# Idle matmuls on the PE ahead of the front and of layer one, and a new layout and schedule for the late layer-one weight loads

A Trainium2 kernel in raw Bass, reviewed for correctness before it was run.

## The reference

~~~python
import numpy as np
import jax
import jax.numpy as jnp
def _softmax(x, axis=-1):
    return jax.nn.softmax(x, axis=axis)
def _gelu(x):
    return jax.nn.gelu(x, approximate=True)
def _silu(x):
    return jax.nn.silu(x)
def _sigmoid(x):
    return jax.nn.sigmoid(x)
def _layernorm(x, axis=-1, eps=1e-05):
    m = jnp.mean(x, axis=axis, keepdims=True)
    v = jnp.var(x, axis=axis, keepdims=True)
    return (x - m) / jnp.sqrt(v + eps)
def _scatter_add(tgt, idx, src, axis=0):
    return tgt.at[idx].add(src)
def _segment_sum(src, seg, n):
    return jax.ops.segment_sum(src, seg, n)
kernel_name = 'mk_prb_d2_jaxref_r8_2960ca'
def setup_inputs(seed: int=0):
    np.random.seed(seed)
    _w = jnp.asarray
    def _L0_attn_setup():
        import jax, jax.numpy as jnp
        import numpy as np
        BATCH, SEQ, HIDDEN = (2, 512, 512)
        HEADS, HEAD_DIM, BLOCK = (32, 128, 32)
        LAYER_IDX, N_LAYERS = (1, 32)
        EPS = 1e-05
        def _decays():
            base = 1.0 / 2.0 ** (8.0 / HEADS)
            exponent = jnp.arange(HEADS, dtype=jnp.float32) + 1.0
            factor = 1.0 - LAYER_IDX / (N_LAYERS - 1 + 1e-05) + 1e-05
            slope = (base ** exponent * factor)[:, None, None]
            r = jnp.arange(BLOCK, dtype=jnp.float32) + 1.0
            q_decay = jnp.exp(-slope * r[:, None])
            k_decay = jnp.exp(-slope * (BLOCK - r)[:, None])
            diff = r[:, None] - r[None, :]
            diag = slope[None] * diff[None, None]
            diag = jnp.where(diag >= 0, -diag, -jnp.inf)
            diag_decay = jnp.exp(diag)
            block_decay = jnp.exp(-slope * BLOCK)
            return (q_decay, k_decay, diag_decay, block_decay)
        key = jax.random.key(seed)
        ks = jax.random.split(key, 5)
        s = 0.02
        return {'hidden_states': jax.random.normal(ks[0], (BATCH, SEQ, HIDDEN), jnp.float32), 'qkv_w': jax.random.normal(ks[1], (3 * HEADS * HEAD_DIM, HIDDEN), jnp.float32) * s, 'out_w': jax.random.normal(ks[2], (HIDDEN, HEADS * HEAD_DIM), jnp.float32) * s, 'gate_w': jax.random.normal(ks[3], (HEADS * HEAD_DIM, HIDDEN), jnp.float32) * s, 'norm_w': jnp.ones((HEADS * HEAD_DIM,), jnp.float32)}
    _L0_attn_in = _L0_attn_setup()
    def _L0_ffn_setup():
        import jax, jax.numpy as jnp
        import numpy as np
        DIM = 512
        INTER = 128
        E = 16
        GROUPS = 4
        LIM = 2
        K = 2
        SHARED_INTER = 2 * INTER
        SCALE = 1.0
        key = jax.random.key(seed)
        ks = jax.random.split(key, 16)
        def n(k, shape, s=0.02):
            return jax.random.normal(k, shape, jnp.float32) * s
        return {'x': jax.random.normal(ks[0], (1, 256, DIM), jnp.float32), 'router_w': n(ks[1], (DIM, E)), 'router_b': n(ks[2], (E,)), 'router_bias': n(ks[3], (E,), 1.0), 'ew1': n(ks[4], (E, DIM, INTER)), 'eb1': n(ks[5], (E, INTER)), 'ew2': n(ks[6], (E, DIM, INTER)), 'eb2': n(ks[7], (E, INTER)), 'ew3': n(ks[8], (E, INTER, DIM)), 'eb3': n(ks[9], (E, DIM)), 'sw1': n(ks[10], (DIM, SHARED_INTER)), 'sb1': n(ks[11], (SHARED_INTER,)), 'sw2': n(ks[12], (DIM, SHARED_INTER)), 'sb2': n(ks[13], (SHARED_INTER,)), 'sw3': n(ks[14], (SHARED_INTER, DIM)), 'sb3': n(ks[15], (DIM,))}
    _L0_ffn_in = _L0_ffn_setup()
    def _L1_attn_setup():
        import jax, jax.numpy as jnp
        import numpy as np
        H = 512
        D = H // 4
        key = jax.random.key(seed)
        k1, k2, k3, k4, k5 = jax.random.split(key, 5)
        x = jax.random.normal(k1, (4, 512, H), dtype=jnp.float32)
        s_in = 1.0 / np.sqrt(H)
        Wqkv = jax.random.normal(k2, (H, 3 * D), dtype=jnp.float32) * s_in
        bqkv = jax.random.normal(k3, (3 * D,), dtype=jnp.float32) * 0.01
        Wo = jax.random.normal(k4, (D, H), dtype=jnp.float32) * (1.0 / np.sqrt(D))
        bo = jax.random.normal(k5, (H,), dtype=jnp.float32) * 0.01
        return {'x': x, 'Wqkv': Wqkv, 'bqkv': bqkv, 'Wo': Wo, 'bo': bo}
    _L1_attn_in = _L1_attn_setup()
    def _L1_ffn_setup():
        import jax, jax.numpy as jnp
        import numpy as np
        BATCH, SEQ, D = (2, 256, 512)
        K, TOPK, RANK = (64, 16, 16)
        ALPHA = 32.0
        SCALING = ALPHA / RANK
        key = jax.random.key(seed)
        k1, k2, k3, k4 = jax.random.split(key, 4)
        x = jax.random.normal(k1, (BATCH, SEQ, D), dtype=jnp.float32)
        A = jax.random.normal(k2, (K, RANK, D), dtype=jnp.float32) * 0.02
        B = jax.random.normal(k3, (K, D, RANK), dtype=jnp.float32) * 0.02
        Wr = jax.random.normal(k4, (K, D), dtype=jnp.float32) * 0.02
        return {'x': x, 'A': A, 'B': B, 'Wr': Wr}
    _L1_ffn_in = _L1_ffn_setup()
    _d = {'L0_attn_hidden_states': _L0_attn_in['hidden_states'], 'L0_attn_qkv_w': _L0_attn_in['qkv_w'], 'L0_attn_out_w': _L0_attn_in['out_w'], 'L0_attn_gate_w': _L0_attn_in['gate_w'], 'L0_attn_norm_w': _L0_attn_in['norm_w'], 'L0_ffn_router_w': _L0_ffn_in['router_w'], 'L0_ffn_router_b': _L0_ffn_in['router_b'], 'L0_ffn_router_bias': _L0_ffn_in['router_bias'], 'L0_ffn_ew1': _L0_ffn_in['ew1'], 'L0_ffn_eb1': _L0_ffn_in['eb1'], 'L0_ffn_ew2': _L0_ffn_in['ew2'], 'L0_ffn_eb2': _L0_ffn_in['eb2'], 'L0_ffn_ew3': _L0_ffn_in['ew3'], 'L0_ffn_eb3': _L0_ffn_in['eb3'], 'L0_ffn_sw1': _L0_ffn_in['sw1'], 'L0_ffn_sb1': _L0_ffn_in['sb1'], 'L0_ffn_sw2': _L0_ffn_in['sw2'], 'L0_ffn_sb2': _L0_ffn_in['sb2'], 'L0_ffn_sw3': _L0_ffn_in['sw3'], 'L0_ffn_sb3': _L0_ffn_in['sb3'], 'L1_attn_Wqkv': _L1_attn_in['Wqkv'], 'L1_attn_bqkv': _L1_attn_in['bqkv'], 'L1_attn_Wo': _L1_attn_in['Wo'], 'L1_attn_bo': _L1_attn_in['bo'], 'L1_ffn_A': _L1_ffn_in['A'], 'L1_ffn_B': _L1_ffn_in['B'], 'L1_ffn_Wr': _L1_ffn_in['Wr']}
    _x0 = _d['L0_attn_hidden_states']
    _d['L0_attn_hidden_states'] = jax.random.normal(jax.random.fold_in(jax.random.key(seed), 1), (8, 256, 512), dtype=_x0.dtype)
    del _x0
    return _d
def reference(L0_attn_hidden_states, L0_attn_qkv_w, L0_attn_out_w, L0_attn_gate_w, L0_attn_norm_w, L0_ffn_router_w, L0_ffn_router_b, L0_ffn_router_bias, L0_ffn_ew1, L0_ffn_eb1, L0_ffn_ew2, L0_ffn_eb2, L0_ffn_ew3, L0_ffn_eb3, L0_ffn_sw1, L0_ffn_sb1, L0_ffn_sw2, L0_ffn_sb2, L0_ffn_sw3, L0_ffn_sb3, L1_attn_Wqkv, L1_attn_bqkv, L1_attn_Wo, L1_attn_bo, L1_ffn_A, L1_ffn_B, L1_ffn_Wr):
    def _L0_attn_ref(hidden_states, qkv_w, out_w, gate_w, norm_w):
        import jax, jax.numpy as jnp
        import numpy as np
        BATCH, SEQ, HIDDEN = (2, 512, 512)
        HEADS, HEAD_DIM, BLOCK = (32, 128, 32)
        LAYER_IDX, N_LAYERS = (1, 32)
        EPS = 1e-05
        def _decays():
            base = 1.0 / 2.0 ** (8.0 / HEADS)
            exponent = jnp.arange(HEADS, dtype=jnp.float32) + 1.0
            factor = 1.0 - LAYER_IDX / (N_LAYERS - 1 + 1e-05) + 1e-05
            slope = (base ** exponent * factor)[:, None, None]
            r = jnp.arange(BLOCK, dtype=jnp.float32) + 1.0
            q_decay = jnp.exp(-slope * r[:, None])
            k_decay = jnp.exp(-slope * (BLOCK - r)[:, None])
            diff = r[:, None] - r[None, :]
            diag = slope[None] * diff[None, None]
            diag = jnp.where(diag >= 0, -diag, -jnp.inf)
            diag_decay = jnp.exp(diag)
            block_decay = jnp.exp(-slope * BLOCK)
            return (q_decay, k_decay, diag_decay, block_decay)
        b, s, _ = hidden_states.shape
        h, d, bs = (HEADS, HEAD_DIM, BLOCK)
        nb = s // bs
        q_decay, k_decay, diag_decay, block_decay = _decays()
        qkv = jax.nn.silu(hidden_states @ qkv_w.T)
        qkv = qkv.reshape(b, s, h, 3, d)
        q = jnp.moveaxis(qkv[:, :, :, 0], 2, 1)
        k = jnp.moveaxis(qkv[:, :, :, 1], 2, 1)
        v = jnp.moveaxis(qkv[:, :, :, 2], 2, 1)
        def to_blocks(x):
            return jnp.moveaxis(x.reshape(b, h, nb, bs, d), 2, 0)
        qb, kb, vb = (to_blocks(q), to_blocks(k), to_blocks(v))
        def step(kv, blk):
            cq, ck, cv = blk
            scores = jnp.einsum('bhnd,bhmd->bhnm', cq, ck) * diag_decay
            intra = jnp.einsum('bhnm,bhmd->bhnd', scores, cv)
            inter = jnp.einsum('bhnd,bhde->bhne', cq * q_decay, kv)
            kv_next = kv * block_decay + jnp.einsum('bhnd,bhne->bhde', ck * k_decay, cv)
            return (kv_next, intra + inter)
        kv0 = jnp.zeros((b, h, d, d), hidden_states.dtype)
        _, out_blocks = jax.lax.scan(step, kv0, (qb, kb, vb))
        attn = jnp.moveaxis(out_blocks, 0, 2)
        attn = attn.reshape(b, h, s, d).transpose(0, 2, 1, 3).reshape(b, s, h * d)
        xf = attn.astype(jnp.float32)
        xf = xf * jax.lax.rsqrt(jnp.mean(xf * xf, axis=-1, keepdims=True) + EPS)
        normed = norm_w * xf.astype(attn.dtype)
        gate = jax.nn.sigmoid(hidden_states @ gate_w.T)
        return gate * normed @ out_w.T
    def _L0_ffn_ref(x, router_w, router_b, router_bias, ew1, eb1, ew2, eb2, ew3, eb3, sw1, sb1, sw2, sb2, sw3, sb3):
        import jax, jax.numpy as jnp
        import numpy as np
        DIM = 512
        INTER = 128
        E = 16
        GROUPS = 4
        LIM = 2
        K = 2
        SHARED_INTER = 2 * INTER
        SCALE = 1.0
        shape = x.shape
        xt = x.reshape(-1, DIM)
        T = xt.shape[0]
        logits = xt @ router_w + router_b
        scores = jax.nn.softmax(logits.astype(jnp.float32), axis=-1) + router_bias
        g = scores.reshape(T, GROUPS, E // GROUPS)
        _, gidx = jax.lax.top_k(g.max(axis=-1), LIM)
        keep = jnp.zeros((T, GROUPS), bool).at[jnp.arange(T)[:, None], gidx].set(True)
        masked = jnp.where(keep[:, :, None], g, -jnp.inf).reshape(T, E)
        _, idx = jax.lax.top_k(masked, K)
        vals = (jnp.take_along_axis(scores, idx, axis=1) * SCALE).astype(x.dtype)
        gate = jnp.zeros((T, E), x.dtype).at[jnp.arange(T)[:, None], idx].add(vals)
        def step(y, p):
            w1, b1, w2, b2, w3, b3, ge = p
            h = jax.nn.silu(xt @ w1 + b1) * (xt @ w2 + b2)
            return (y + ge[:, None] * (h @ w3 + b3), None)
        y, _ = jax.lax.scan(step, jnp.zeros_like(xt), (ew1, eb1, ew2, eb2, ew3, eb3, gate.T))
        z = jax.nn.silu(xt @ sw1 + sb1) * (xt @ sw2 + sb2) @ sw3 + sb3
        return (y + z).reshape(shape)
    def _L1_attn_ref(x, Wqkv, bqkv, Wo, bo):
        import jax, jax.numpy as jnp
        import numpy as np
        H = 512
        D = H // 4
        B, S, C = x.shape
        d = C // 4
        qkv = jnp.einsum('bsc,cf->bsf', x, Wqkv) + bqkv
        qkv = qkv.reshape(B, S, 3, d)
        q, k, v = (qkv[:, :, 0], qkv[:, :, 1], qkv[:, :, 2])
        scale = 1.0 / jnp.sqrt(jnp.float32(d)).astype(x.dtype)
        attn = jnp.einsum('bqd,bkd->bqk', q, k) * scale
        attn = jax.nn.softmax(attn, axis=-1)
        out = jnp.einsum('bqk,bkd->bqd', attn, v)
        return jnp.einsum('bqd,dc->bqc', out, Wo) + bo
    def _L1_ffn_ref(x, A, B, Wr):
        import jax, jax.numpy as jnp
        import numpy as np
        BATCH, SEQ, D = (2, 256, 512)
        K, TOPK, RANK = (64, 16, 16)
        ALPHA = 32.0
        SCALING = ALPHA / RANK
        prefix = x.shape[:-1]
        xf = x.reshape(-1, x.shape[-1])
        N = xf.shape[0]
        scores = xf @ Wr.T
        top_vals, top_idx = jax.lax.top_k(scores, TOPK)
        gates = jax.nn.softmax(top_vals, axis=-1)
        G = jnp.zeros((N, K), xf.dtype).at[jnp.arange(N)[:, None], top_idx].set(gates)
        h = jnp.einsum('nd,krd->nkr', xf, A)
        out = jnp.einsum('nkr,kdr->nd', h * G[:, :, None], B)
        return (out * SCALING).reshape(*prefix, -1)
    x = L0_attn_hidden_states
    xn = _layernorm(x, axis=-1)
    x = x + _L0_attn_ref(xn, L0_attn_qkv_w, L0_attn_out_w, L0_attn_gate_w, L0_attn_norm_w) + _L0_ffn_ref(xn, L0_ffn_router_w, L0_ffn_router_b, L0_ffn_router_bias, L0_ffn_ew1, L0_ffn_eb1, L0_ffn_ew2, L0_ffn_eb2, L0_ffn_ew3, L0_ffn_eb3, L0_ffn_sw1, L0_ffn_sb1, L0_ffn_sw2, L0_ffn_sb2, L0_ffn_sw3, L0_ffn_sb3)
    xn = _layernorm(x, axis=-1)
    x = x + _L1_attn_ref(xn, L1_attn_Wqkv, L1_attn_bqkv, L1_attn_Wo, L1_attn_bo) + _L1_ffn_ref(xn, L1_ffn_A, L1_ffn_B, L1_ffn_Wr)
    return x
_drawn_inputs = setup_inputs
def setup_inputs(seed=0):
    import zlib
    import numpy as np
    out = dict(_drawn_inputs(seed))
    spreads = {'L0_attn_norm_w': (1.0, 0.2)}
    factors = {'L0_ffn_router_w': 8.0,
     'L0_ffn_router_b': 188.473,
     'L0_ffn_eb1': 8.0,
     'L0_ffn_eb2': 8.0,
     'L0_ffn_sb1': 34.896,
     'L0_ffn_sb2': 34.097,
     'L0_ffn_sb3': 2.806,
     'L1_attn_bqkv': 6.473,
     'L1_attn_bo': 7.254,
     'L1_ffn_A': 3.648,
     'L1_ffn_B': 3.499,
     'L1_ffn_Wr': 4.041}
    for name, (base, spread) in spreads.items():
        noise = np.random.default_rng([zlib.crc32(name.encode()), seed]).standard_normal(out[name].shape)
        drawn = base * np.exp(spread * noise) if base else spread * noise
        out[name] = jnp.asarray(drawn.astype(out[name].dtype))
    for name, factor in factors.items():
        out[name] = (out[name] * factor).astype(out[name].dtype)
    return out
~~~

## The kernel before

This version passed the check below.

Parts that the change does not touch are left out, as marked.

~~~python
import math
from contextlib import ExitStack
import numpy as np
import concourse.bass as bass
from concourse import mybir
F32 = mybir.dt.float32
F32R = mybir.dt.float32r
I32 = mybir.dt.int32
ALU = mybir.AluOpType
ACT = mybir.ActivationFunctionType
AX_X = mybir.AxisListType.X
P = 128
B, S, D = 8, 256, 512
T = B * S
NT = T // P
KC = D // P
GT = 512
NG = T // GT
TPG = GT // P
EPS = 1e-5
H, DH = 32, 128
NP_ = H // 2
SEC = KC * P
NSEC = 6
WCOLS = NSEC * SEC + 2 * SEC
OCOLS = 2 * D
MC = S + P
GROWS = 3 * 32
E, INTER, GROUPS = 16, 128, 4
K1, RANK = 64, 16
NR = K1 * RANK // P
NEG = -3.0e38
L_R = 3 * SEC
L_O = L_R + KC * K1
L_A = L_O + D
L_B = L_A + NR * SEC
L_USED = L_B + NR * D
SLOT_T = 256
CHOSEN = 2
NTILES = E + (CHOSEN * T - E) // SLOT_T
SLOTS = NTILES * SLOT_T
PIECE_A, PIECE = 2 * P, 192
PIECES_A = NR * SEC // PIECE_A
PIECES = PIECES_A + L_A // PIECE
L_ALL = L_USED
LATE_COLS, EARLY = D, 4
STEP = next(n for n in range(9, NTILES) if math.gcd(n, NTILES) == 1)
BACK = pow(STEP, -1, NTILES)
ROUND = 1.5 * 2.0 ** 23
NTHR = T // SLOT_T
C_TRI, C_ONES, C_EARLY, C_THR, C_TILE = 0, P, 2 * P, 2 * P + E * E, 2 * P + E * E + NTHR
C_ALL = C_TILE + NTILES
LINE, HOME = 1024, 256
def at_home(at):
    return at + (HOME - at) % LINE
# ... lines 56 to 61 left out
        self.eng.wait_ge(self.sem, self.n)
def rsqrt(v, a_sem, n, chain, var, root, rstd):
    v.wait_ge(a_sem, n)
    chain.link(v.reciprocal(rstd, root))
    chain.link(v.tensor_tensor(rstd, rstd, var, ALU.mult))
    chain.link(v.tensor_tensor(root, root, rstd, ALU.add))
    chain.link(v.tensor_scalar(root, root, 0.5, None, ALU.mult))
    chain.link(v.reciprocal(rstd, root))
def three_passes(pe, out, parts, start, stop):
    n = len(parts)
    for i, (wh, wl, mh, ml) in enumerate(parts):
        pe.matmul(out, wh, mh, start=start and i == 0, stop=False, skip_group_check=True)
        pe.matmul(out, wh, ml, start=False, stop=False, skip_group_check=True)
        ins = pe.matmul(out, wl, mh, start=False, stop=stop and i == n - 1, skip_group_check=True)
    return ins
def two_layers(nc, x, w_pairs, o_pairs, decay, norm_w, router_w, router_rows, route_consts, token_ids, zeros, shared_w,
               shared_o, shared_b, ex, b3, l1_w, b_qkv, b_o, sel, ident_in, out):
    x_tiles = x.rearrange("b (s p) d -> (b s) p d", p=P)
    out_tiles = out.rearrange("b (s p) d -> (b s) p d", p=P)
    xn_dram = nc.dram_tensor("xn_rows", (T, D), F32, kind="Internal").ap()
    x1_dram = nc.dram_tensor("x1_rows", (HT, D), F32, kind="Internal").ap()
    token_slots = nc.dram_tensor("token_slots", (SLOTS, 1), I32, kind="Internal").ap()
    y_slots = nc.dram_tensor("y_slots", (SLOTS, D), F32, kind="Internal").ap()
    with ExitStack() as top:
        ident = top.enter_context(nc.sbuf_tensor("ident", [P, P], F32))
        slot_of = top.enter_context(nc.sbuf_tensor("slot_of", [P, CHOSEN, NT], I32))
        gate_of = top.enter_context(nc.sbuf_tensor("gate_of", [P, CHOSEN, NT], F32))
        expert_of = top.enter_context(nc.sbuf_tensor("expert_of", [P, NTILES], I32))
        token_at = top.enter_context(nc.sbuf_tensor("token_at", [P, SLOTS // P], I32))
        acc_at = -(-nc.sbuf_base // 32) * 32
        acc = top.enter_context(nc.sbuf_tensor("acc", [P, NT, D], F32))
        assert acc_at % LINE == HOME
        table_in = top.enter_context(nc.semaphore("token_table_in"))
        w1_at = at_home(nc.sbuf_top - 2 * 4 * L_ALL - LINE + 1)
        w1h, w1l = (nc.alloc_sbuf_tensor_at(f"l1_w{c}", [P, L_ALL], F32R, offset=w1_at + 4 * L_ALL * i)
                    for i, c in enumerate("hl"))
        w1_late = nc.alloc_sbuf_tensor_at("l1_w_late", [P, L_USED - L_B], F32, offset=w1_at + 4 * (L_ALL + L_B))
        experts_in = (ex, l1_w, xn_dram, y_slots, ident, expert_of, token_at, table_in, w1h, w1l)
        layer_one_in = (w1h, w1l, w1_late, l1_w, b_qkv, b_o, ident, acc, slot_of, gate_of, y_slots, out_tiles)
        with ExitStack() as ctx:
            attention(nc, ctx, x_tiles, xn_dram, x1_dram, token_slots, w_pairs, o_pairs, decay, norm_w, router_w,
                      router_rows, route_consts, token_ids, zeros, shared_w, shared_o, shared_b, b3, ident_in,
                      ident, acc, acc_at, slot_of, gate_of, expert_of, token_at, table_in, experts_in, layer_one_in)
class Routing:
    def __init__(self, logits, rows, consts, work, small, sem):
# ... lines 107 to 155 left out
    def mask_groups(self, v):
# ... lines 157 to 166 left out
        c.link(v.tensor_tensor(by_group[1], by_group[1], spread, ALU.add))
    def masks(self, v, done):
        c = self.chain
        mark = self.cmp[0][:, 0:NT * E].rearrange("p (t e) -> p t e", e=E)
        self.largest(self.lg, self.m0, mark, E)
        c.link(v.scalar_tensor_tensor(self.lg, self.m0, NEG, self.lg, ALU.mult, ALU.add))
        self.largest(self.lg, self.m1, mark, E)
        v.tensor_tensor(self.lg, self.m0, self.m1, ALU.add).then_inc(done, 1)
        v.wait_ge(done, 1)
    def running(self, v, cur, other, step, length):
        while step < length:
# ... lines 178 to 256 left out
FACTORS = {1: (A11, B11), 2: (A12, B21), 3: (S4, B22), 4: (A22, T4), 5: (S1, T1), 6: (S2, T2), 7: (S3, T3)}
BANK = {1: 0, 2: 0, 5: 2, 3: 2, 6: 1, 7: 1, 4: 1}
ORDER = (1, 5, 6, 2, 7, 3, 4)
WBLK = 2 * P
WSEC = 7 * WBLK
RAW = 2 * SEC
HT = T // 2
HTILES = HT // P
UNITS = NP_
TOTAL = {"pe_p": 456, "pe_s": 128, "pe_av": 64, "pe_out": 136, "pe_sums": 1, "a_c": 388, "a_sq": 64,
# ... lines 267 to 270 left out
GROUP_OF = ((0, 0), (1, 0), (0, 2), (1, 2))
PIECE_N, SCORE_N = (1, 2, 5, 7), (3, 4, 6, 8)
class Round:
    SPLIT = {"front0": {"v": 2, "q": 6, "k": 10, "g": 14}, "front1": {"q": 4, "k": 8, "v": 10, "g": 14},
# ... lines 275 to 277 left out
    SUMMED = {"front0": {"q": 4, "k": 8, "g": 12}, "front1": {"q": 4, "k": 8, "g": 12}, "first": {"q": 4, "k": 8},
              "second": {"g": 4, "q": 8, "k": 12}, "even": {"g": 4, "v0": 8, "v1": 12, "q": 16, "k": 20},
              "odd": {"g": 4, "q": 8, "k": 12}}
    READY = {"second": (-4, 0, 6, 8), "even": (-4, 0, 6, 14), "odd": (-4, 0, 6), "end": (-4, 0)}
    PLACE = {"front0": {"q": 0, "k": 1, "g": 2, "v": 3}, "front1": {"q": 0, "k": 1, "g": 2, "v": 3},
# ... lines 283 to 325 left out
FRONT = [Round(f"front{h}") for h in range(2)]
FIRST, SECOND, END = (Round(k) for k in ("first", "second", "end"))
def zero(n):
    return isinstance(n, int) and n == 0
def attention(nc, ctx, x_tiles, xn_dram, x1_dram, token_slots, w_pairs, o_pairs, decay, norm_w, router_w,
# ... lines 331 to 333 left out
    def sb(name, shape, dt=F32):
        return ctx.enter_context(nc.sbuf_tensor(name, shape, dt))
    def sem(name):
        return ctx.enter_context(nc.semaphore(name))
# ... lines 338 to 396 left out
    def piece(place, i):
        return slice(place * WSEC + i * GT, place * WSEC + min((i + 1) * GT, WSEC))
    def add_up(pool, place, done, n):
        blk = [w_in[:, place * WSEC + i * WBLK:place * WSEC + (i + 1) * WBLK] for i in range(7)]
        pool.tensor_tensor(blk[S3], blk[A11], blk[S1], ALU.subtract).then_inc(done, 1)
        pool.wait_ge(done, n + 1)
        pool.tensor_tensor(blk[S1], blk[S1], blk[A22], ALU.add).then_inc(done, 1)
        pool.wait_ge(done, n + 2)
        pool.tensor_tensor(blk[S2], blk[S1], blk[A11], ALU.subtract).then_inc(done, 1)
        pool.wait_ge(done, n + 3)
        pool.tensor_tensor(blk[S4], blk[A12], blk[S2], ALU.subtract).then_inc(done, 1)
    def pair_section(p, j):
        cols = w_pairs[p]
# ... lines 410 to 416 left out
    class Blocks:
# ... lines 418 to 445 left out
        def sums(self, eng):
            at, done, n = self.at, x_sum, 4 * self.m
            eng.wait_ge(x_pe_xt, 16 * self.m + 8)
            eng.tensor_tensor(at[T1], at[B12], at[B11], ALU.subtract).then_inc(done, 1)
            eng.wait_ge(done, n + 1)
            eng.tensor_tensor(at[T3], at[B22], at[B12], ALU.subtract).then_inc(done, 1)
            eng.wait_ge(done, n + 2)
            eng.tensor_tensor(at[T2], at[B22], at[T1], ALU.subtract).then_inc(done, 1)
            eng.wait_ge(done, n + 3)
            eng.tensor_tensor(at[T4], at[B21], at[T2], ALU.subtract).then_inc(done, 1)
        def route(self, pe, t, bank):
            pe.wait_ge(x_v_xl, 16 * self.m + 16)
# ... lines 458 to 513 left out
    with ExitStack() as inner:
        ps = [inner.enter_context(nc.psum_tensor(f"bank{i}", [P, GT], F32)) for i in range(8)]
        pj, sc, ot, op = ps[0:3], ps[3:5], ps[5], ps[6:8]
        x_pe_xt, x_a_xh, x_v_xl, x_sum, x_pe_rt, x_a_rt, x_pe_lg, x_v_lg = (
            sem(f"x_{n}") for n in ("pe_xt", "a_xh", "v_xl", "sum", "pe_rt", "a_rt", "pe_lg", "v_lg"))
# ... lines 519 to 538 left out
        p_comb, p_sq, x_fin, w_lo = (sem(n) for n in ("p_comb", "p_sq", "x_fin", "w_lo"))
        blocks = [Blocks(0, ps[3:8], [gT[:, 0, :], early_sums[0][:], gT[:, 1, :], early_sums[1][:]]),
                  Blocks(1, sc + [pj[0], pj[2]])]
        dma_rows = [sem(f"dma_rows{g}") for g in range(2)]
        def bring(sp, r, what, src):
            place = r.place(what)
            to = w_in[:, place * WSEC:place * WSEC + RAW]
            if what == "g":
                to = to.rearrange("q (t c) -> q t c", t=2)
            sp.dma_start(to, src).then_inc(dma_w[place], 16)
        def bring_values(sp, r, k):
            place = r.place(f"v{k}")
            for t in range(2):
                at = place * WSEC + t * 2 * WBLK
                to = w_in[:, at:at + 2 * WBLK].rearrange("q (f c) -> q f c", f=2)
                sp.dma_start(to, values_part(r.m, t, k)).then_inc(dma_w[place], 16)
        def front():
            first = [Normed(g, ms[:, 0, 64 * g:64 * g + 64]) for g in range(2)]
            s_x = [[sem(f"dma_x0_{t}") for t in range(TPG)], sem("dma_x1")]
            s_id, s_small = sem("dma_ident"), sem("dma_small")
            r_raw = yf[:, 0:KC * E].rearrange("p (k e) -> p k e", k=KC)
            def sync(sp):
                for t in range(TPG):
                    sp.dma_start(rows[t], x_tiles[t]).then_inc(s_x[0][t], 16)
                sp.dma_start(ident[:], ident_in).then_inc(s_id, 16)
                bring(sp, FRONT[0], "v", pair_section(0, "v"))
                for t in range(TPG, HTILES):
                    sp.dma_start(rows[t], x_tiles[t]).then_inc(s_x[1], 16)
                sp.dma_start(yf[:, 0:KC * E], router_w).then_inc(s_small, 16)
                for j in range(2):
                    bring(sp, FRONT[0], "qk"[j], pair_section(0, j))
                sp.dma_start(nw[:], norm_w).then_inc(s_small, 16)
                sp.dma_start(sbias, shared_b).then_inc(s_small, 16)
                for g in range(2):
                    sp.wait_ge(ln_xn, g + 1)
                    sp.wait_ge(ln_xa, g + 1)
                    for t in range(g * TPG, (g + 1) * TPG):
                        sp.dma_start(xn_dram[t * P:(t + 1) * P, :], rows[t]).then_inc(dma_xn, 16)
                for g in range(2):
                    for t in range(TPG):
                        sp.dma_start(now[:, g * TPG + t, :], x_tiles[HTILES + g * TPG + t]).then_inc(s_later[g], 16)
                bring(sp, FRONT[0], "g", pair_section(0, 2))
                sp.dma_start(token_slots.rearrange("(c n) o -> c (n o)", c=P // 8),
                             zeros.rearrange("(c n) -> c n", c=P // 8)).then_inc(dma_z, 16)
                sp.wait_ge(dma_xn, 16 * HTILES)
            def tensor(pe):
                pe.wait_ge(s_id, 16)
                pe.wait_ge(ln_xn, 1)
                pe.wait_ge(ln_xa, 1)
                for n in range(4):
                    blocks[0].transpose(pe, n)
            def scalar(a):
                first[0].roots(a)
                first[0].scale_rest(a, rows[0:TPG])
                for i in range(2):
                    if i == 0:
                        a.wait_ge(dma_w[3], 16)
                    a.copy(wh[:, piece(3, i)], w_in[:, piece(3, i)]).then_inc(w_hi, 1)
                for n in range(4):
                    blocks[0].high(a, n)
                section_high(a, "q", 0)
                first[1].roots(a)
# ... lines 601 to 609 left out
                first[0].statistics(v, rows[0:TPG], arrived=s_x[0])
                first[0].scale_two(v, rows[0:TPG])
                v.wait_ge(s_x[1], 16 * TPG)
                for t in range(2):
                    v.bn_stats(first[1].stat[:, t, :], rows[TPG + t])
                for n in range(4):
                    blocks[0].low(v, n)
                first[1].statistics(v, rows[TPG:HTILES], 2)
                first[1].scale_two(v, rows[TPG:HTILES])
                for n in range(4, 8):
                    blocks[0].low(v, n)
                blocks[0].sums(v)
                for n in range(8, 16):
                    blocks[0].low(v, n)
            def gpsimd(pool):
                pool.memset(ones, 1.0)
                pool.wait_ge(ln_xn, 1)
                for i in range(2):
                    cols = piece(3, i)
                    pool.wait_ge(w_hi, i + 1)
                    pool.tensor_tensor(wl[:, cols], w_in[:, cols], wh[:, cols].bitcast(F32), ALU.subtract).then_inc(w_lo, 1)
                pool.wait_ge(dma_w[0], 16)
                add_up(pool, 0, p_comb, 0)
                pool.wait_ge(ln_xn, 2)
                pool.wait_ge(dma_w[1], 16)
                add_up(pool, 1, p_comb, 4)
                pool.wait_ge(s_small, 48)
                pool.tensor_scalar(nw[:], nw[:], 0.5, None, ALU.mult).then_inc(p_rw, 1)
                pool.tensor_copy(rwh[:], r_raw).then_inc(p_rw, 1)
                pool.wait_ge(p_rw, 2)
                pool.tensor_tensor(rwl[:], r_raw, rwh[:].bitcast(F32), ALU.subtract).then_inc(p_rw, 1)
# ... lines 641 to 648 left out
        def half(h):
# ... lines 650 to 652 left out
            if last:
# ... lines 654 to 661 left out
                b3s = wh[0:GROWS, 2 * WSEC + RAW:2 * WSEC + RAW + D]
                experts = routed_experts(nc, sem, xh_at, ps, *experts_in, w_at,
                                         lambda eng: wait(eng, pe_p, product_n(END, 1, 4)))
                layer1 = layer_one(nc, sem, xh_at, ps, *layer_one_in, experts["stored"], experts["late"])
            else:
                refill = blocks[1]
# ... lines 668 to 680 left out
            V_ORDER = (0, 3, 2, 1)
# ... lines 682 to 689 left out
            def taken_n(r, what, j):
                if r.end:
                    return r.takes + ("ab", "t5", "a", "c").index(what) + 4 * j + 1
                if what == "v":
                    if r.first and j in early:
# ... lines 695 to 1118 left out
            def scalar(a):
# ... lines 1120 to 1127 left out
                def take(r, j, what):
# ... lines 1129 to 1142 left out
                    if what == "t5":
# ... lines 1144 to 1148 left out
                        if j and r.end:
                            wait(a, v_sh, 1)
                        a.copy(t5[:], pj[2][:]).then_inc(a_c, 1)
                        return
                    if what in "ec" and j == 0 and not r.first and not r.end:
# ... lines 1154 to 1430 left out
            def vector(v):
# ... lines 1432 to 1467 left out
                def summed(r, j, what):
                    if what == "c":
                        wait(v, pe_p, product_n(r, j, 6))
                        wait(v, a_c, taken_n(r, "t5", j))
                        v.tensor_tensor(pj[2][:], pj[1][:], t5[:], ALU.add).then_inc(v_c, 1)
                    else:
                        wait(v, pe_p, product_n(r, j, 7))
                        v.tensor_tensor(t5[:], pj[1][:], t5[:], ALU.add).then_inc(v_c, 1)
                def gated(u, g):
                    wait(v, pe_av, 4 * u + g + 1)
# ... lines 1478 to 1872 left out
        with nc.Block() as block:
# ... lines 1874 to 1890 left out
            def _(pool):
                for part in parts:
                    part["gpsimd"](pool)
def routed_experts(nc, new_sem, at, ps, ex, l1_w, xn_dram, y_slots, ident, expert_of, token_at, table_in, w1h, w1l,
                   blocks_end, blocks_used):
    end = at
# ... lines 1897 to 1931 left out
    def all_steps(eng, run, cut=None):
# ... lines 1933 to 1945 left out
        for r in range(last, (NTILES + 1) // 2):
            for b in range(2):
                run(r, b)
    def tile(r, b, ahead, n=NTILES):
        r, b = r + (b + ahead) // 2, (b + ahead) % 2
        i = r * 2 + b
# ... lines 1952 to 1968 left out
    def sync(sp):
# ... lines 1970 to 1979 left out
        def load_piece(i, b, a_first):
# ... lines 1981 to 1983 left out
            n = PIECE_A if of_a(i, a_first) else PIECE
            sp.dma_start(l1raw[b][:, 0:n], l1_w[:, piece(i, a_first)]).then_inc(dma_l1[b], 16)
        def lead():
            blocks_used(sp)
            load12(0, 0)
            load3(0, 0)
        def run(r, b, a_first=True):
# ... lines 1991 to 1997 left out
            if is_tile and isinstance(i, int) and i == NTILES - 1:
                for k, done in enumerate((a_y, v_y)):
                    sp.wait_ge(done, i + 1)
                    sp.dma_start(y_tiles[i][:, k:k + 1, :], yb[n][:, k:k + 1, :]).then_inc(dma_y[n], 16)
            elif is_tile:
# ... lines 2003 to 2123 left out
    def gpsimd(pool):
# ... lines 2125 to 2141 left out
        def run(r, b, a_first=True):
# ... lines 2143 to 2152 left out
            if is_tile:
                gather(n)
            is_3, i3, _, n3 = tile(r, b, 1)
            if is_3:
                pool.wait_ge(a_hi3, i3 + 1)
# ... lines 2158 to 2162 left out
def layer_one(nc, new_sem, at, ps, w1h, w1l, w1_late, l1_w, b_qkv, b_o, ident, acc, slot_of, gate_of, y_slots, out_tiles,
# ... lines 2164 to 2172 left out
    wq, wr, wo, wb = ((w1h[:, a:b], w1l[:, a:b])
                          for a, b in ((0, L_R), (L_R, L_O), (L_O, L_A), (L_B, L_USED)))
    stage = sb("l1_stage", [P, TPG, D])
    pr = sb("l1_p", [P, TPG, S])
# ... lines 2177 to 2201 left out
    rstd = sb("l1_rstd", [P, TPG])
    mx = sb("l1_mx", [P, TPG])
    sm = sb("l1_sum", [P, TPG])
    unused = sb("l1_unused", [P, 1])
    assert end <= at_home(nc.sbuf_top - 2 * 4 * L_ALL - LINE + 1)
    mb, hb, ob = ps[0:2], ps[2:4], ps[4:8]
    dma_c = sem("l1_dma_c")
    SCALE = float(np.float32(1.0) / np.sqrt(np.float32(DH)))
    names = ("pe_h", "pe_m", "pe_out", "a_qkv", "a_vt", "a_st", "a_exp", "a_rexp", "a_gh", "a_pt", "a_oh", "a_hh",
             "v_chain", "v_r", "v_nm", "v_max", "v_prob", "v_g", "v_ol", "v_hf", "v_hl", "v_fin",
             "v_var", "a_root", "v_xn", "a_xh", "v_xl", "p_bo", "v_comb", "dma_out")
    q = {n: sem(f"l1_{n}") for n in names}
    dma_y = [[sem(f"l1_dma_y{i}_{t}") for t in range(TPG)] for i in range(CHOSEN)]
    dma_bo = sem("l1_dma_bo")
    by_rank = [w[:, L_A:L_B].rearrange("p (k r m) -> p r k m", k=KC, r=NR) for w in (w1h, w1l)]
    by_gate = l1_w[:, L_B:L_USED].rearrange("(b r) (a d) -> r a b d", r=RANK, d=D)
    dma_late, a_late, lo_late = late
    dma_rest = sem("l1_dma_rest")
    late_cols = [(slice(L_B + k * LATE_COLS, L_B + (k + 1) * LATE_COLS), slice(k * LATE_COLS, (k + 1) * LATE_COLS))
                 for k in range(NR)]
    def rows_of(g, i, t):
        if i:
            return pt[t - 2][:] if t >= 2 else pr[:, 2 * t:2 * t + 2, :].rearrange("p a s -> p (a s)")
        return stage[:, t, :]
    events = []
    for g in range(NG + 1):
        mix = [[("hid", g - 1, j), ("mix", g - 1, j)] if g else [] for j in range(NR)]
        if g:
            mix[1] = mix[1][1:]
            mix[0] = mix[0][1:] if g == 1 else [("hid", g - 1, 1)] + mix[0][1:]
        if g == 0:
# ... lines 2233 to 2252 left out
    QKV = (2, 0, 1)
    h_fill, h_taken, m_fill, m_taken = {}, [], {}, []
    for what, g, i in events:
        if what in ("qkv", "part", "hid"):
            h_fill[what, g, i] = len(h_taken)
            h_taken.append({"part": (q["a_qkv"], i + 1), "qkv": (q["a_qkv"], 3 * g + (i + 1) % 3 + 4),
                            "hid": (q["v_hf"], NR * g + i + 1)}[what])
        if what not in ("qkv", "part", "hid", "mix") and what not in quiet:
            m_fill[what, g, i] = len(m_taken)
# ... lines 2262 to 2269 left out
    def tensor(pe):
# ... lines 2271 to 2275 left out
        def outputs(g, i):
            pe.wait_ge(q["v_hl"], NR * g + i + 1)
            if g == 0:
                pe.wait_ge(lo_late, PIECES + i + 1)
            c = slice(i * D, (i + 1) * D)
            for t in range(TPG):
                m = slice(t * P, (t + 1) * P)
                ins = three_passes(pe, ob[t][:], [(hh[i % 2][:, m], hl[i % 2][:, m], wb[0][:, c], wb[1][:, c])],
                                   False, i == NR - 1)
                if i == NR - 1:
                    ins.then_inc(q["pe_out"], 1)
        def attended(g, first, last):
            pe.wait_ge(q["v_ol"], g + 1)
            for t in range(first, last):
                if g:
                    pe.wait_ge(q["v_fin"], TPG * (g - 1) + t + 1)
                tt = slice(t * P, (t + 1) * P)
                three_passes(pe, ob[t][:], [(oh[:, tt], ol[:, tt], wo[0], wo[1])], True, False)
        for what, g, i in events:
            if what in quiet:
                continue
            if what == "part":
                bank = fill(hb, h_fill, h_taken, (what, g, i))
                s0 = i // 3 * S
                for half in range(2):
                    if i % 3 == 0:
                        pe.wait_ge(q["v_xl"], 2 * (i // 3) + half + 1)
                    parts = []
                    for k in (2 * half, 2 * half + 1):
                        c = slice(i % 3 * SEC + k * P, i % 3 * SEC + (k + 1) * P)
                        parts.append((wq[0][:, c], wq[1][:, c], xh[0][:, k, s0:s0 + S], xl[0][:, k, s0:s0 + S]))
                    ins = three_passes(pe, bank[:, 0:S], parts, half == 0, half == 1)
                ins.then_inc(q["pe_h"], 1)
                continue
# ... lines 2310 to 2327 left out
            if what == "mix":
                if i == 0:
                    attended(g, 0, TPG)
                else:
                    outputs(g, i - 1)
                if i == NR - 1:
                    outputs(g, i)
                continue
            bank = fill(mb, m_fill, m_taken, (what, g, i))
            if what == "scores_t":
                parts = [(wr[0][:, k * K1:(k + 1) * K1], wr[1][:, k * K1:(k + 1) * K1], xh[g % 2][:, k, :],
                          xl[g % 2][:, k, :]) for k in range(KC)]
                ins = three_passes(pe, bank[0:K1, :], parts, True, True)
            elif what == "route":
                pe.wait_ge(q["a_st"], g + 1)
                for t in range(TPG):
                    ins = pe.transpose(bank[:, t * K1:(t + 1) * K1], st[:, t * P:(t + 1) * P], ident[0:K1, 0:K1])
            elif what == "xt":
                if g == 0:
# ... lines 2347 to 2349 left out
                for t in range(TPG):
                    tile, k = (i // 2 * 2 + t % 2, i % 2 * 2 + t // 2) if g == 0 else (t, i)
                    ins = pe.transpose(bank[:, t * P:(t + 1) * P], stage[:, tile, k * P:(k + 1) * P], ident[:])
            elif what == "vt":
                pe.wait_ge(q["a_qkv"], 3 * g + 4 if g else 6)
                for t in range(TPG):
                    ins = pe.transpose(bank[:, t * P:(t + 1) * P], qkv[:, 2, t * P:(t + 1) * P], ident[:])
            elif what == "score":
                if g == i == 0:
# ... lines 2359 to 2364 left out
            elif what == "gates":
                pe.wait_ge(q["v_g"], g + 1)
                for t in range(TPG):
                    ins = pe.transpose(bank[:, t * P:(t + 1) * P], gg[:, t, :, :].rearrange("p k c -> p (k c)"),
                                       ident[:])
            elif what == "probs":
                pe.wait_ge(q["v_prob"], 2 * g + i + 1)
                for kt in range(2):
                    for t in range(2):
                        ins = pe.transpose(bank[:, kt * S + t * P:kt * S + (t + 1) * P],
                                           pr[:, 2 * i + t, kt * P:(kt + 1) * P], ident[:])
            elif what == "attend":
                pe.wait_ge(q["a_pt"], 2 * g + 2)
                for b in range(2):
                    for kt in range(2):
                        ins = pe.matmul(bank[:, b * S:(b + 1) * S], vt[:, 2 * b + kt, :],
                                        pt[b][:, kt * S:(kt + 1) * S], start=kt == 0, stop=kt == 1)
            ins.then_inc(q["pe_m"], 1)
    def scalar(a):
        def late_high(k):
            cols, src = late_cols[k]
            if k == 0:
                a.wait_ge(dma_late, 16 * ((PIECES + 1) // 2 + 2 * EARLY))
            if k == EARLY:
                a.wait_ge(dma_rest, 32 * (NR - EARLY))
            a.copy(w1h[:, cols], w1_late[:, src]).then_inc(a_late, 1)
        for k in range(EARLY):
            late_high(k)
        for what, g, i in events:
            if what == ("norm" if g else "stats"):
                n = g + 2 if g else i + 1
                t2 = slice(0, TPG) if g else slice(2 * i, 2 * i + 2)
                a.wait_ge(q["v_var"], n)
                a.activation(root[:, t2], var[:, t2], ACT.Sqrt).then_inc(q["a_root"], 1)
                if n == 2:
                    a.activation(unused[:], ident[:, 0:1], ACT.Exp)
            if (what, i) == ("top", 0):
                a.wait_ge(q["v_nm"], g + 1)
                for t in range(TPG):
                    ins = a.activation(gates[:, t, :], sr[:, t, :], ACT.Exp, bias=nm[:, t:t + 1])
                ins.then_inc(q["a_rexp"], 1)
            if what in quiet or what in ("route", "hid"):
                continue
# ... lines 2408 to 2422 left out
            if what == "mix":
                a.wait_ge(q["v_hf"], NR * g + i + 1)
                a.copy(hh[i % 2][:], hf[:]).then_inc(q["a_hh"], 1)
                if g == 0 and EARLY + i < NR:
                    late_high(EARLY + i)
                continue
            n = m_fill[what, g, i]
            bank = mb[n % 2]
            if what == "score":
                a.wait_ge(q["v_max"], 2 * g + i + 1)
                for t in range(2):
                    ins = a.activation(pr[:, 2 * i + t, :], bank[:, t * S:(t + 1) * S], ACT.Exp,
                                       bias=mx[:, 2 * i + t:2 * i + t + 1], scale=SCALE,
                                       accum_out=sm[:, 2 * i + t:2 * i + t + 1])
                ins.then_inc(q["a_exp"], 1)
                continue
            a.wait_ge(q["pe_m"], n + 1)
            if what == "xt":
                a.copy(*x_part(xh, g, i, bank)).then_inc(q["a_xh"], 1)
            elif what == "scores_t":
                a.copy(st, bank[0:K1, :]).then_inc(q["a_st"], 1)
            elif what == "vt":
                a.copy(vt[:].rearrange("p t d -> p (t d)"), bank[:]).then_inc(q["a_vt"], 1)
            elif what == "gates":
                if g:
                    a.wait_ge(q["v_hf"], NR * g)
                a.copy(gt[:], bank[:]).then_inc(q["a_gh"], 1)
            elif what == "probs":
                a.copy(pt[i][:], bank[:]).then_inc(q["a_pt"], 1)
            elif what == "attend":
                a.copy(oh[:], bank[:]).then_inc(q["a_oh"], 1)
    def vector(v):
        c = Chain(v, q["v_chain"])
        for what, g, i in events:
            if what in ("vt", "qkv", "part", "hid", "probs", "scores_t", "gates"):
# ... lines 2458 to 2546 left out
            if what == "mix":
# ... lines 2548 to 2551 left out
                if NR * g + i:
                    v.wait_ge(q["v_hl"], NR * g + i)
                v.tensor_tensor(hf[:], hb[h % 2][:], gt[:], ALU.mult).then_inc(q["v_hf"], 1)
                v.wait_ge(q["a_hh"], NR * g + i + 1)
                v.tensor_tensor(hl[i % 2][:], hf[:], hh[i % 2][:].bitcast(F32),
                                ALU.subtract).then_inc(q["v_hl"], 1)
                if i == NR - 1:
                    for t in range(TPG):
                        tile = acc[:, g * TPG + t, :]
                        v.wait_ge(q["pe_out"], g * TPG + t + 1)
                        v.wait_ge(q["p_bo"], g * TPG + t + 1)
                        v.tensor_tensor(tile, ob[t][:], tile, ALU.add).then_inc(q["v_fin"], 1)
                continue
            n = m_fill[what, g, i]
            bank = mb[n % 2]
            if what == "route":
                v.wait_ge(q["pe_m"], n + 1)
# ... lines 2569 to 2588 left out
    def gpsimd(pool):
# ... lines 2590 to 2599 left out
        def late_low(*ks):
            for k in ks:
                cols, src = late_cols[k]
                pool.wait_ge(a_late, PIECES + k + 1)
                pool.tensor_tensor(w1l[:, cols], w1_late[:, src], w1h[:, cols].bitcast(F32),
                                   ALU.subtract).then_inc(lo_late, 1)
        for done, n in stored:
            pool.wait_ge(done, n)
        for t in range(TPG):
            for i in range(CHOSEN):
                gather(0, i, [t])
        late_low(*range(EARLY))
        gather(1, 0)
        pool.wait_ge(dma_bo, 16)
        for g in range(NG):
            for t in range(g * TPG, (g + 1) * TPG):
                if t % TPG == 0:
                    pool.wait_ge(q["v_xn"], g + 2)
                pool.tensor_tensor(acc[:, t, :], acc[:, t, :], bo[:], ALU.add).then_inc(q["p_bo"], 1)
            if 0 < g < NG - 1:
                gather(g + 1, 0)
            if g < NG - 1:
                gather(g + 1, 1)
            if g == 0:
                late_low(*range(EARLY, NR))
    def sync(sp):
        sp.dma_start(bq[:], b_qkv).then_inc(dma_c, 16)
        for k in range(NR):
            if k == EARLY:
                sp.wait_ge(dma_y[1][TPG - 1], 16)
            for j in range(2):
                to = w1_late[j:P:2, k * D:(k + 1) * D]
                sp.dma_start(to, by_gate[NR * j + k]).then_inc(dma_late if k < EARLY else dma_rest, 16)
        sp.wait_ge(q["v_xn"], 2)
        sp.dma_start(bo[:], b_o.partition_broadcast(P)).then_inc(dma_bo, 16)
        for t in range(NT):
            sp.wait_ge(q["v_fin"], t + 1)
            sp.dma_start(out_tiles[t], acc[:, t, :]).then_inc(q["dma_out"], 16)
        sp.wait_ge(q["dma_out"], 16 * NT)
    return {"sync": sync, "tensor": tensor, "scalar": scalar, "vector": vector, "gpsimd": gpsimd}
def decay_tables():
    slope = (1.0 / 2.0 ** (8.0 / H)) ** (np.arange(H) + 1.0) * (1.0 - 1.0 / (31 + 1e-5) + 1e-5)
    n_m = np.arange(S)[None, :] - np.arange(P)[:, None]
    d = np.where(n_m >= 0, np.exp(-slope[:, None, None] * np.maximum(n_m, 0)), 0.0).astype(np.float32)
    d = np.concatenate([d, d[:, :, :P]], 2)
    return np.ascontiguousarray(d.reshape(NP_, 2, P, MC).transpose(0, 2, 1, 3))
def route_consts():
    def rows(x):
# ... lines 2648 to 2654 left out
def layouts(a):
# ... lines 2656 to 2664 left out
    wqkv = a["L1_attn_Wqkv"].reshape(KC, P, 3, DH).transpose(1, 2, 0, 3).reshape(P, 3 * SEC)
    wa = a["L1_ffn_A"].reshape(NR, P, KC, P).transpose(3, 0, 2, 1).reshape(P, NR * SEC)
    wb = a["L1_ffn_B"].transpose(0, 2, 1).reshape(NR, P, D).transpose(1, 0, 2).reshape(P, NR * D)
    return {
        "x": a["L0_attn_hidden_states"],
# ... lines 2670 to 2682 left out
        "b3": np.concatenate([a["L0_ffn_eb3"], a["L0_ffn_sb3"][None]], 0),
        "l1_w": np.concatenate([wqkv, chunks(a["L1_ffn_Wr"].T).reshape(P, KC * K1), a["L1_attn_Wo"], wa, wb,
                                np.zeros((P, L_ALL - L_USED), np.float32)], 1),
        "b_qkv": a["L1_attn_bqkv"].reshape(3, DH).T,
        "b_o": a["L1_attn_bo"],
        "sel": np.repeat(np.eye(K1, dtype=np.float32), RANK, axis=1),
        "ident_in": np.eye(P, dtype=np.float32),
    }
def kernel(**inputs):
# ... lines 2692 to 2695 left out
    for name, a in layouts({k: np.asarray(v) for k, v in inputs.items()}).items():
        a = np.ascontiguousarray(a)
        arrays[f"in_{name}_dram"] = a
        aps[name] = nc.dram_tensor(f"in_{name}_dram", a.shape, mybir.dt.from_np(a.dtype), kind="ExternalInput").ap()
    aps["out"] = nc.dram_tensor("out_dram", (B, S, D), F32, kind="ExternalOutput").ap()
# ... lines 2701 to 2703 left out
~~~

## The change

The change keeps the PE array clocked up by running dummy matmuls while it would otherwise wait: 31 on a zeroed scratch tile before the first transposes, and 28 on the identity once the first gathered row tile of layer one has landed. It also loads each late block of the second factor with one 128-partition DMA instead of two 64-partition ones, by splitting the rows as `(q r)` with `r=NR`. Those loads now wait until some of the row gathers have landed, so that the gathers get the DMA bandwidth first. ScalarE takes the first four blocks after its second `xt` copy rather than before any other layer-one work.

~~~diff
--- before.py
+++ after.py
@@ -36,8 +36,9 @@
 L_B = L_A + NR * SEC
 L_USED = L_B + NR * D
 SLOT_T = 256
 CHOSEN = 2
+IDLE_FRONT, IDLE_ROWS = 31, 28
 NTILES = E + (CHOSEN * T - E) // SLOT_T
 SLOTS = NTILES * SLOT_T
 PIECE_A, PIECE = 2 * P, 192
 PIECES_A = NR * SEC // PIECE_A
@@ -73,8 +74,11 @@
         pe.matmul(out, wh, mh, start=start and i == 0, stop=False, skip_group_check=True)
         pe.matmul(out, wh, ml, start=False, stop=False, skip_group_check=True)
         ins = pe.matmul(out, wl, mh, start=False, stop=stop and i == n - 1, skip_group_check=True)
     return ins
+def keep_running(pe, bank, tile, n):
+    for _ in range(n):
+        pe.matmul(bank[:, 0:P], tile, tile, start=True, stop=True)
 def two_layers(nc, x, w_pairs, o_pairs, decay, norm_w, router_w, router_rows, route_consts, token_ids, zeros, shared_w,
                shared_o, shared_b, ex, b3, l1_w, b_qkv, b_o, sel, ident_in, out):
     x_tiles = x.rearrange("b (s p) d -> (b s) p d", p=P)
     out_tiles = out.rearrange("b (s p) d -> (b s) p d", p=P)
@@ -555,8 +559,10 @@
         def front():
             first = [Normed(g, ms[:, 0, 64 * g:64 * g + 64]) for g in range(2)]
             s_x = [[sem(f"dma_x0_{t}") for t in range(TPG)], sem("dma_x1")]
             s_id, s_small = sem("dma_ident"), sem("dma_small")
+            p_idle = sem("p_idle_tile")
+            idle_tile = t5[:, 0:P]
             r_raw = yf[:, 0:KC * E].rearrange("p (k e) -> p k e", k=KC)
             def sync(sp):
                 for t in range(TPG):
                     sp.dma_start(rows[t], x_tiles[t]).then_inc(s_x[0][t], 16)
@@ -581,8 +587,10 @@
                 sp.dma_start(token_slots.rearrange("(c n) o -> c (n o)", c=P // 8),
                              zeros.rearrange("(c n) -> c n", c=P // 8)).then_inc(dma_z, 16)
                 sp.wait_ge(dma_xn, 16 * HTILES)
             def tensor(pe):
+                pe.wait_ge(p_idle, 1)
+                keep_running(pe, ps[0], idle_tile, IDLE_FRONT)
                 pe.wait_ge(s_id, 16)
                 pe.wait_ge(ln_xn, 1)
                 pe.wait_ge(ln_xa, 1)
                 for n in range(4):
@@ -621,8 +629,9 @@
                 blocks[0].sums(v)
                 for n in range(8, 16):
                     blocks[0].low(v, n)
             def gpsimd(pool):
+                pool.memset(idle_tile, 0.0).then_inc(p_idle, 1)
                 pool.memset(ones, 1.0)
                 pool.wait_ge(ln_xn, 1)
                 for i in range(2):
                     cols = piece(3, i)
@@ -2213,9 +2222,9 @@
     q = {n: sem(f"l1_{n}") for n in names}
     dma_y = [[sem(f"l1_dma_y{i}_{t}") for t in range(TPG)] for i in range(CHOSEN)]
     dma_bo = sem("l1_dma_bo")
     by_rank = [w[:, L_A:L_B].rearrange("p (k r m) -> p r k m", k=KC, r=NR) for w in (w1h, w1l)]
-    by_gate = l1_w[:, L_B:L_USED].rearrange("(b r) (a d) -> r a b d", r=RANK, d=D)
+    by_gate = l1_w[:, L_B:L_USED].rearrange("(q r) (a d) -> r a q d", r=NR, d=D)
     dma_late, a_late, lo_late = late
     dma_rest = sem("l1_dma_rest")
     late_cols = [(slice(L_B + k * LATE_COLS, L_B + (k + 1) * LATE_COLS), slice(k * LATE_COLS, (k + 1) * LATE_COLS))
                  for k in range(NR)]
@@ -2290,8 +2299,10 @@
                 if g:
                     pe.wait_ge(q["v_fin"], TPG * (g - 1) + t + 1)
                 tt = slice(t * P, (t + 1) * P)
                 three_passes(pe, ob[t][:], [(oh[:, tt], ol[:, tt], wo[0], wo[1])], True, False)
+        pe.wait_ge(dma_y[0][0], 16)
+        keep_running(pe, mb[0], ident[:], IDLE_ROWS)
         for what, g, i in events:
             if what in quiet:
                 continue
             if what == "part":
@@ -2383,14 +2394,12 @@
     def scalar(a):
         def late_high(k):
             cols, src = late_cols[k]
             if k == 0:
-                a.wait_ge(dma_late, 16 * ((PIECES + 1) // 2 + 2 * EARLY))
+                a.wait_ge(dma_late, 16 * ((PIECES + 1) // 2 + EARLY))
             if k == EARLY:
-                a.wait_ge(dma_rest, 32 * (NR - EARLY))
+                a.wait_ge(dma_rest, 16 * (NR - EARLY))
             a.copy(w1h[:, cols], w1_late[:, src]).then_inc(a_late, 1)
-        for k in range(EARLY):
-            late_high(k)
         for what, g, i in events:
             if what == ("norm" if g else "stats"):
                 n = g + 2 if g else i + 1
                 t2 = slice(0, TPG) if g else slice(2 * i, 2 * i + 2)
@@ -2438,8 +2447,11 @@
                 continue
             a.wait_ge(q["pe_m"], n + 1)
             if what == "xt":
                 a.copy(*x_part(xh, g, i, bank)).then_inc(q["a_xh"], 1)
+                if (g, i) == (0, 1):
+                    for k in range(EARLY):
+                        late_high(k)
             elif what == "scores_t":
                 a.copy(st, bank[0:K1, :]).then_inc(q["a_st"], 1)
             elif what == "vt":
                 a.copy(vt[:].rearrange("p t d -> p (t d)"), bank[:]).then_inc(q["a_vt"], 1)
@@ -2623,14 +2635,12 @@
             if g == 0:
                 late_low(*range(EARLY, NR))
     def sync(sp):
         sp.dma_start(bq[:], b_qkv).then_inc(dma_c, 16)
-        for k in range(NR):
-            if k == EARLY:
-                sp.wait_ge(dma_y[1][TPG - 1], 16)
-            for j in range(2):
-                to = w1_late[j:P:2, k * D:(k + 1) * D]
-                sp.dma_start(to, by_gate[NR * j + k]).then_inc(dma_late if k < EARLY else dma_rest, 16)
+        for first, done, t in ((0, dma_late, 1), (EARLY, dma_rest, TPG - 1)):
+            sp.wait_ge(dma_y[1][t], 16)
+            for k in range(first, first + EARLY):
+                sp.dma_start(w1_late[:, k * D:(k + 1) * D], by_gate[k]).then_inc(done, 16)
         sp.wait_ge(q["v_xn"], 2)
         sp.dma_start(bo[:], b_o.partition_broadcast(P)).then_inc(dma_bo, 16)
         for t in range(NT):
             sp.wait_ge(q["v_fin"], t + 1)
~~~

## The check

The check is the build for the chip, then a run in the instruction-level simulator with its race detector on. The run must end, and the outputs must be finite and agree with the reference within bounds. The ways it can end:

A. it passes
B. a data race: two accesses to the same memory (SBUF, PSUM or DRAM) that nothing orders, a PSUM bank conflict among them
C. a semaphore race: a wait that different increments can meet, or an increment or clear that is not ordered with a wait and can change what the wait sees
D. deadlock or hang: instructions wait on each other for ever, whether the build finds the cycle, the simulator stops, or the run times out
E. NaN or inf turns up in an output or on the way
F. wrong values: finite, but they differ from the reference by more than the check allows
G. a read of memory that was never written or still holds another tile's data, or an access out of bounds
H. the build refuses the kernel: no space, an operand or instruction that the hardware rules do not allow, or a check of the builder such as low-precision accumulation
I. the chip stops the program with an error

## The review, before the run

**Layout of `by_gate` (highest risk of wrong values).** Host `wb` puts expert 8a + p//16, rank p%16 at row p, block a.
- Before: `by_gate[NR*j+k]` took row 16b + 8j + k and sent it to partition 2(8a+b)+j. Partition 2e+j of block k therefore held expert e, rank 8j+k.
- After: q has 16 values and r has 8. Row 8q+k of block a goes to partition 16a+q. Its expert is 8a + q//2 and its rank is 8(q%2)+k, and 16a+q = 2(8a+q//2)+q%2. The mapping is the same.
- The source is [8,16,512] against a [128,512] destination. The old code already paired [8,8,512] with 64 partitions, so the differing ranks are not new.

**Counts.**
- `PIECES` is 16 + 2304/192 = 28, so the piece loads put 14 increments of 16 on `dma_late`.
- Four late loads follow, and ScalarE waits for `16 * ((PIECES + 1) // 2 + EARLY)` = 288, which is exactly the total.
- `dma_rest` gets 4×16 = 64, and the wait is `16 * (NR - EARLY)` = 64.
- The two trips of the new loop cover k = 0..3 and 4..7, and NR is 8. `a_late` and `lo_late` counts are unchanged.

**Semaphore waits on `dma_y`.** These semaphores are incremented again for group 1, so each wait at 16 is checked here for coming before the second increment.
- SP's waits on `dma_y[1][1]` and `dma_y[1][3]` precede its `dma_bo` load. Pool issues `gather(1, 1)` only after `pool.wait_ge(dma_bo, 16)`.
- PE's new `pe.wait_ge(dma_y[0][0], 16)` is the delicate one, because `gather(1, 0)` comes before the `dma_bo` wait. The chain is PE wait, `xt` (0,1), `pe_m`, ScalarE's copy, `late_high`, `a_late`, `late_low(*range(EARLY))`, `gather(1, 0)`. Moving `late_high` behind `xt` (0,1) puts it into this chain.

**Deadlock.**
- ScalarE now stops inside the event list for `dma_late`. Those loads need only `dma_y[1][1]`, from a group-0 gather that Pool issues before `late_low`.
- PE waits for the first gather, which needs only `stored`. Neither depends on layer-one work by PE or ScalarE, so there is no cycle.
- `xt` (0,1) occurs once, so the four copies happen once and precede the copies under `mix`.

**PSUM bank 0 in layer one.** `mb[0]` is `ps[0]`, used by earlier stages.
- The idle matmuls start after `dma_y[0][0]`, which follows Pool's `stored` waits. Those cover the stored expert outputs, which come after the PSUM reads behind them.
- The following fills of the bank are on the same engine. Per the TensorE page of the Trainium skill, matmuls complete in program order, so no wait is needed there.
- Each idle matmul is a closed group with `start=True, stop=True`, so it leaves no open sum.

**PSUM bank 0 in the front.** No earlier user exists. `blocks[0]` transposes use `ps[3:8]`. The next fill of bank 0 should open its group with a start, which clears the bank's bits (PSUM page of the Trainium skill). Nothing reads the idle result.

**`idle_tile` = `t5[:, 0:P]`.**
- Pool zeroes it as its first instruction and increments `p_idle`. PE waits for 1, so there is no unwritten read.
- The first visible later writer is ScalarE's `a.copy(t5[:], pj[2][:])`, which copies a later PE product and so follows the idle reads.
- This place deserves the least trust. The allocation of `t5`, and any use of it in the front's hidden lines, are not shown. An alias with a buffer that is loaded early would be a race.

**Late weight region.** `w1_late` overlays `w1l[:, L_B:]`, and Pool's subtraction is elementwise in place, as before. Loads start later than before, so no earlier user becomes less protected. PE still waits `lo_late` before using `wb`.

**Build.** One more semaphore, no new SBUF. The operands are 128×128, and `ident` and, by its uses, `t5` are F32. The remaining unknown is the semaphore total.

**Numerics.** Idle products are zeros or the identity and are never read.

Chances: A 0.88, B 0.04, C 0.03, D 0.01, E 0.005, F 0.01, G 0.01, H 0.01, I 0.005.
Forecast: A.

## The result

The version passed the check. It also gave the right result on a Trainium2 chip.

## Which parts matter

Each of these was run through the same check:

- the change without its part at lines 2294 to 2392 (from `for what, g, i in events:`) of the kernel before: deadlocked ("DeadlockException: Deadlock detected! / simulate(): machine quiescent with 64 timeline(s) still parked — deadlock: /   core 0 I-11297: parked on SemWait { wait: SyncWait { sync_type: semaphore, id: 193, ant_name: Some("e_dma_l10"), wait_mode: sem_ge_imm, wait_value: Some(352), wait_reg: None }, receive_overhead_ns: 8 }")
- the change without its part at lines 2442 to 2632 (from `elif what == "scores_t":`) of the kernel before: was refused by the build ("AssertionError: in_.size() = 65536, out.size() = 32768 in_.shape = (8, 16, 512), out.shape = (64, 512) /   line 1883, in attention: @block.sync /   line 1886, in _: part["sync"](sp)")

## Why

The version passes. Two of its safe points are decided by the runs with a part left out. The rest is traced through the printed lines and was not isolated by any run.

**Increments on `dma_late` and the wait.** Each late block used to arrive as two DMAs of 64 partitions and now arrives as one of 128. ScalarE's wait became `16 * ((PIECES + 1) // 2 + EARLY)`. With `PIECES` = 16 + 12 = 28 that is 16 × (14 + 4) = 288, the whole total.

The run without lines 2294 to 2392 kept the old wait beside the new loads, kept the four copies before the event loop, and also left out PE's idle matmuls in layer one. In ScalarE's code, `late_high(0)` then stands before the event loop and waits for 16 × (14 + 8) = 352. In SP's code the four early loads stand before `sp.wait_ge(q["v_xn"], 2)`, and with them the total ends at 288. No instruction holds the missing 64. The tool reports `wait_value: Some(352)` on `e_dma_l10`, which is this sum and confirms the 14 in the wait. `rsqrt` waits for a ScalarE semaphore, so by the printed lines `v_xn` should need ScalarE's roots and SP would stop there too.

**Source split and destination.** `by_gate` with `(q r)` gives blocks of [8, 16, 512], which fill 128 partitions. The run without lines 2442 to 2632 kept the old loads into `w1_late[j:P:2, ...]`. The build refused it: 65536 elements against 32768.

Element counts alone do not prove the row order. Row 8q+k of block a lands on partition 16a+q, the partition that the old pair of loads gave it, and the passing comparison agrees. Splitting as `(r q)` would keep the shape and permute the rows (not run).

**PE's wait on `dma_y[0][0]`.** Pool increments this semaphore again in `gather(1, 0)`, and here the wait for 16 comes before that. The printed chain is PE's wait, `xt` (0,1), ScalarE's copy, `late_high`, `a_late`, `late_low(*range(EARLY))`, `gather(1, 0)`. If the four copies had stayed before the event loop with the right count, this chain would be gone, and only the gather's unprinted lines could order the two (not run).

**SP's waits on `dma_y[1][t]`.** Both stand before the `dma_bo` load. Pool issues `gather(1, 1)` after `pool.wait_ge(dma_bo, 16)`.

**Idle matmuls.** In the front, `pool.memset(idle_tile, 0.0).then_inc(p_idle, 1)` precedes `pe.wait_ge(p_idle, 1)`. Without the memset and the wait, PE would read bytes that no printed line has written (not run). In both places each matmul has `start=True, stop=True`, nothing reads its result, and the next fill of the bank is by PE again.

**Not settled.** No run removes the idle matmuls alone or the new place of `late_high` alone. Nothing above shows whether the version is faster. That `t5` is free in the front rests on the pass, since some of its uses are not printed.

## On a chip

The run on a Trainium2 chip gave the right result, so the values are no longer open for that run. The clock effect, which is the purpose of the idle matmuls, remains open: the TensorE page of the Trainium skill says that the array's clock follows recent activity in a free-running window, and no timing is shown here.

## The review in hindsight

The forecast was right. The deciding step was the count: 14 piece loads plus 4 late loads give 288, "which is exactly the total". The run that kept the old wait stopped at a wait for 352, which confirms the 14 in the wait; with the pass it puts the delivered total at 288 or more and below 352.

Its source shape of [8,16,512] is the one in the build's refusal. It also checked the row mapping partition by partition rather than stopping at the shape, which mattered because a permuted split can have the same shape.

The review tied the new PE wait on `dma_y[0][0]` to the new place of `late_high`. The order it names holds on the printed lines, but no run shows that the two need each other, and lines 2590 to 2599, where the gather would be defined, could hold another order.

It put least trust in `t5`. The pass shows no fault there, and the lines that would close the point by reading are left out.

## What to carry to other kernels

When several DMAs are merged into one, recount every wait on their semaphore: here a wait left at the old total of 352 against 288 delivered stopped the whole kernel. Change the source view and the destination slices together, then trace rows to partitions by number. The build compares element counts and would not by that see a permuted order of the same size.
